# A change to a kernel

A Trainium2 kernel in raw Bass. Each change is traced through the code before it is run; then its result is given, and at the end why.

## The inputs

From the reference program:

~~~python
kernel_name = 'mk_lm_tower_d1_tok_ids1024_r4_67f6c7'
~~~

The reference program's inputs, by name, type and shape:

~~~text
x: int32 [64, 128]
L0_tok_domain_map: int32 [50257]
L0_tok_emb_table: float32 [50257, 256]
L0_tok_W_exp: float32 [8, 32, 256]
L0_tok_W_proj: float32 [8, 256, 32]
L0_attn_beta: float32 [16]
L0_attn_Wq: float32 [256, 256]
L0_attn_bq: float32 [256]
L0_attn_Wk: float32 [256, 256]
L0_attn_bk: float32 [256]
L0_attn_Wv: float32 [256, 256]
L0_attn_bv: float32 [256]
L0_attn_Wo: float32 [256, 256]
L0_attn_bo: float32 [256]
L0_ffn_Wg: float32 [256, 8]
L0_ffn_bg: float32 [8]
L0_ffn_We: float32 [256, 256]
L0_ffn_be: float32 [256]
~~~

## The kernel

This version passes the check below.

~~~python
import concourse.bass as bass
from concourse import mybir
from contextlib import ExitStack
FP32 = mybir.dt.float32
BF16 = mybir.dt.bfloat16
FP32R = mybir.dt.float32r
INT32 = mybir.dt.int32
ALU = mybir.AluOpType
ACT = mybir.ActivationFunctionType
AX = mybir.AxisListType
SEQ, BATCH = 64, 128
DIM = 256
VOCAB = 50257
N_DOM, EXPAND = 8, 32
HEADS, D_HEAD = 16, 16
DILATION = 4
N_EXP = 8
LN_EPS = 1e-5
TOKENS = SEQ * BATCH
TILE = 128
CHUNK = 2 * TILE
N_CHUNK = TOKENS // CHUNK
BLOCK = 32
BLOCKS = TILE // BLOCK
HALVES = DIM // 128
QUAD_HEADS = HEADS // 4
C_IDENT, C_MASK, C_SLOT, C_DOMAIN, C_END = 0, 128, 160, 164, 166
class Chunk:
    def __init__(self, offset, j=None):
        self.par = offset % 2
        self.quad = offset % 4
        self.k = offset if j is None else 4 * j + offset
        self.pair = offset // 2 if j is None else 2 * j + offset // 2
IDS_LAG, LAST_LAG = -2, 5
LOOP_FROM, LOOP_TO = 10, 30
def run_steps(engine, step):
    def peeled(n):
        step(lambda lag: Chunk(n - lag) if 0 <= n - lag < N_CHUNK else None)
    for n in range(LOOP_FROM):
        peeled(n)
    with engine.Fori(0, (LOOP_TO - LOOP_FROM) // 4) as j:
        for s in range(4):
            step(lambda lag: Chunk(LOOP_FROM + s - lag, j))
    for n in range(LOOP_TO, N_CHUNK + LAST_LAG):
        peeled(n)
def is_first(c):
    return isinstance(c.k, int) and c.k == 0
def wait_past(engine, sem, count):
    if not isinstance(count, int) or count > 0:
        engine.wait_ge(sem, count)
def at_most_all(count, per_chunk=1):
    return min(count, per_chunk * N_CHUNK) if isinstance(count, int) else count
def build_lm_tower(nc, ids, domain_map, emb_table, w_exp, w_proj, wq, wk, wv, wo, bo, wg, bg, we, be,
                   columns, consts, out):
    ctx = ExitStack()
    with ctx:
        def sb(name, shape, dt=FP32):
            return ctx.enter_context(nc.sbuf_tensor(name, shape, dt))
        def sem(name):
            return ctx.enter_context(nc.semaphore(name))
        const_sb = sb("const_sb", [128, C_END])
        ident = const_sb[:, C_IDENT:C_IDENT + 128]
        causal = const_sb[:, C_MASK:C_MASK + BLOCK]
        slot_mask = const_sb[:, C_SLOT:C_SLOT + 4]
        row_domain = const_sb[:, C_DOMAIN:C_DOMAIN + 2]
        ident_bf = sb("ident_bf", [128, 128], BF16)
        ones_bf = sb("ones_bf", [128, 128], BF16)
        w_exp_sb = sb("w_exp_sb", [128, HALVES, DIM])
        w_proj_sb = sb("w_proj_sb", [128, HALVES, DIM])
        wq_sb = sb("wq_sb", [128, HALVES, DIM])
        wk_sb = sb("wk_sb", [128, HALVES, DIM])
        wv_sb = sb("wv_sb", [128, HALVES, DIM])
        wo_sb = sb("wo_sb", [128, HALVES, DIM])
        wf_sb = sb("wf_sb", [128, HALVES, DIM + N_EXP])
        columns_sb = sb("columns_sb", [128, 4, HALVES])
        bq_sb, bk_sb, bv_sb, beta_sb = (columns_sb[:, n, :] for n in range(4))
        q_scale = sb("q_scale", [128, HALVES])
        q_bias = sb("q_bias", [128, HALVES])
        N_BIAS = 2 * DIM + N_EXP
        parts_of = {name: [sb(f"{name}_{part}", [128, HALVES, width], FP32R) for part in ("hi", "lo")]
                    for name, width in (("w_exp", DIM), ("w_proj", DIM), ("wq", DIM), ("wk", DIM), ("wv", DIM), ("wo", DIM), ("wf", DIM + N_EXP))}
        bias_row = sb("bias_row", [1, N_BIAS])
        bias_rest = sb("bias_rest", [1, N_BIAS])
        bias_rest2 = sb("bias_rest2", [1, N_BIAS])
        bo_sb = sb("bo_sb", [128, DIM])
        bias_parts = sb("bias_parts", [128, N_BIAS], BF16)
        minus_half = sb("minus_half", [128, 2])
        minus_one = sb("minus_one", [128, 2])
        eps = sb("eps", [128, 2])
        def pair(name, shape, dt=FP32):
            return [sb(f"{name}{p}", shape, dt) for p in range(2)]
        id_sb = pair("id_sb", [128, 2], INT32)
        dom_int = pair("dom_int", [128, 2], INT32)
        dom_bf = pair("dom_bf", [128, 2], BF16)
        def four(name, shape, dt=FP32):
            return [sb(f"{name}{p}", shape, dt) for p in range(4)]
        base = pair("base", [128, 2, DIM])
        base_hi = pair("base_hi", [128, HALVES, CHUNK], FP32R)
        base_lo = pair("base_lo", [128, HALVES, CHUNK], FP32R)
        dom_row = pair("dom_row", [128, CHUNK])
        expert_t = pair("expert_t", [128, HALVES, CHUNK])
        expert_hi = pair("expert_hi", [128, HALVES, CHUNK], FP32R)
        expert_lo = pair("expert_lo", [128, HALVES, CHUNK], FP32R)
        h1 = four("h1", [128, 2, DIM])
        h1_bo = four("h1_bo", [128, 2, DIM])
        xn1 = pair("xn1", [128, 2, DIM])
        xn1_hi = pair("xn1_hi", [128, HALVES, CHUNK], FP32R)
        xn1_lo = pair("xn1_lo", [128, HALVES, CHUNK], FP32R)
        q_t = pair("q_t", [128, HALVES, CHUNK])
        k_t = pair("k_t", [128, HALVES, CHUNK])
        k_slots = pair("k_slots", [128, HALVES, 4, CHUNK])
        v_diag = pair("v_diag", [128, 2, BLOCKS, 4, D_HEAD + 1, 4])
        scores = pair("scores", [128, 16, BLOCK])
        shifted = pair("shifted", [128, 16, BLOCK])
        probs = pair("probs", [128, 16, BLOCK])
        probs_t = [[sb(f"probs_t{p}{t}", [128, 16, BLOCK]) for t in range(2)] for p in range(2)]
        score_max = pair("score_max", [128, 16])
        prob_inv = pair("prob_inv", [128, 2, HEADS])
        context = pair("context", [128, 2, HEADS, D_HEAD])
        ctx_hi = pair("ctx_hi", [128, HALVES, CHUNK], FP32R)
        ctx_lo = pair("ctx_lo", [128, HALVES, CHUNK], FP32R)
        h2 = four("h2", [128, 2, DIM])
        xn2 = pair("xn2", [128, 2, DIM])
        xn2_hi = pair("xn2_hi", [128, HALVES, CHUNK], FP32R)
        xn2_lo = pair("xn2_lo", [128, HALVES, CHUNK], FP32R)
        out_sb = pair("out_sb", [128, 2, DIM])
        gate_max = pair("gate_max", [128, 2])
        gate_shift = pair("gate_shift", [128, 2, N_EXP])
        gate_exp = pair("gate_exp", [128, 2, N_EXP])
        gate_sum = pair("gate_sum", [128, 2])
        gate_best = pair("gate_best", [128, 2])
        ln = []
        for w in (1, 2):
            ln.append(dict(
                raw=pair(f"ln{w}_raw", [128, 2, 6]), stat=pair(f"ln{w}_stat", [128, 2, 2]),
                var=pair(f"ln{w}_var", [128, 2]), rstd=pair(f"ln{w}_rstd", [128, 2]),
                mr=pair(f"ln{w}_mr", [128, 2]), shift=pair(f"ln{w}_shift", [128, 2])))
        ps = ctx.enter_context(nc.psum_tensor("ps", [128, 8, 512], FP32))
        def halves(bank):
            return ps[:, bank, :].rearrange("p (a n) -> p a n", a=2)
        ps_ctx = ps[:, 0:2, 0:HEADS * (D_HEAD + 1)].rearrange("p t (m e) -> p t m e", m=HEADS)
        ps_bo = ps[:, 0, 0:DIM]
        ps_ctx_t, ps_xn2_t = halves(0), halves(1)
        ps_base_t, ps_attn = halves(2), halves(2)
        ps_k = halves(3)
        ps_scores = [ps[:, bank, :].rearrange("p (m t) -> p m t", t=BLOCK) for bank in (3, 2)]
        ps_ffn = ps[:, 4:6, 0:DIM + N_EXP]
        ps_dom, ps_expert = ps[:, 4, 0:CHUNK], halves(5)
        ps_v = halves(6)
        ps_wo_bv = ps[0:1, 6, 0:DIM]
        ps_q, ps_xn1_t, ps_tok = halves(7), halves(7), halves(7)
        s_consts, s_wexp, s_wproj, s_qkvw, s_wof, s_rows, s_columns = (
            sem(n) for n in ("consts_in", "wexp_in", "wproj_in", "qkv_weights_in", "wo_wffn_in", "bias_rows_in",
                             "columns_in"))
        s_passed = sem("passed")
        s_setup_v, s_setup_g, s_setup_a, s_setup_p = (sem(n) for n in ("setup_vector", "setup_pool", "setup_act",
                                                                       "setup_pe"))
        v_diag_cleared, weights_hi, weights_lo = (sem(n) for n in ("v_diag_cleared", "weights_hi", "weights_lo"))
        ids_in, base_in, dom_in, out_stored = ([sem(f"{n}{p}") for p in range(2)]
                                               for n in ("ids_in", "base_in", "dom_in", "out_stored"))
        dom_cast = sem("dom_cast")
        base_turned, dom_spread, expert_done, tok_done, xn1_turned = (
            sem(n) for n in ("base_turned", "dom_spread", "expert_done", "tok_done", "xn1_turned"))
        q_done, k_done, v_done, ctx_done, ctx_turned, attn_done, xn2_turned, ffn_done = (
            sem(n) for n in ("q_done", "k_done", "v_done", "ctx_done", "ctx_turned", "attn_done", "xn2_turned",
                             "ffn_done"))
        scores_done, scores_masked, max_done, scores_shifted, exp_done, probs_turned = (
                [sem(f"{n}{t}") for t in range(2)]
                for n in ("scores_done", "scores_masked", "max_done", "scores_shifted", "exp_done",
                          "probs_turned"))
        base_hi_saved, dom_saved, expert_hi_saved, xn1_saved, xn1_hi_saved, k_saved, q_saved, v_saved, ctx_hi_saved, xn2_saved, \
            xn2_hi_saved, gate_exp_done = (
                sem(n) for n in ("base_hi_saved", "dom_saved", "expert_hi_saved", "xn1_saved", "xn1_hi_saved", "k_saved", "q_saved",
                                 "v_saved", "ctx_hi_saved", "xn2_saved", "xn2_hi_saved", "gate_exp_done"))
        base_lo_saved, expert_masked, h1_saved, xn1_lo_saved, k_spread, inv_done, ctx_saved, ctx_lo_saved, h2_saved, xn2_lo_saved, gate_max_done, \
            gate_shifted, gate_sum_done, gate_ready, out_saved = (
                sem(n) for n in ("base_lo_saved", "expert_masked", "h1_saved", "xn1_lo_saved", "k_spread", "inv_done", "ctx_saved", "ctx_lo_saved",
                                 "h2_saved", "xn2_lo_saved", "gate_max_done", "gate_shifted", "gate_sum_done",
                                 "gate_ready", "out_saved"))
        ln_raw = [sem(f"ln{w}_raw_done") for w in (1, 2)]
        ln_stat = [sem(f"ln{w}_stat_done") for w in (1, 2)]
        expert_lo_saved, h1_bo_saved = sem("expert_lo_saved"), sem("h1_bo_saved")
        ln_var = [sem(f"ln{w}_var_done") for w in (1, 2)]
        ln_rstd = [sem(f"ln{w}_rstd_done") for w in (1, 2)]
        ln_mr = [sem(f"ln{w}_mr_done") for w in (1, 2)]
        ln_shift = [sem(f"ln{w}_shift_done") for w in (1, 2)]
        def stand_alone(engine, c):
            if not isinstance(c.k, int):
                engine.sem_inc(s_passed, 1)
        ids_by_chunk = ids.rearrange("(c p) t -> c p t", p=128)
        out_by_chunk = out.rearrange("(c t p) f -> c p t f", t=2, p=128)
        block = ctx.enter_context(nc.Block())
        @block.sync
        def _(sp):
            def load_ids(c):
                wait_past(sp, base_in[c.par], 32 * c.pair)
                wait_past(sp, dom_in[c.par], 32 * c.pair)
                stand_alone(sp, c)
                sp.dma_start(id_sb[c.par][:, :], ids_by_chunk[c.k]).then_inc(ids_in[c.par], 16)
            load_ids(Chunk(0))
            load_ids(Chunk(1))
            sp.dma_start(const_sb[:, :], consts).then_inc(s_consts, 16)
            sp.dma_start(columns_sb[:, :, :], columns).then_inc(s_columns, 16)
            sp.dma_start(w_exp_sb[:, :, :], w_exp.rearrange("(a p) m -> p a m", p=128)).then_inc(s_wexp, 16)
            sp.dma_start(w_proj_sb[:, :, :], w_proj.rearrange("(a p) m -> p a m", p=128)).then_inc(s_wproj, 16)
            sp.wait_ge(base_in[0], 32)
            for w, dst in ((wq, wq_sb), (wk, wk_sb), (wv, wv_sb)):
                sp.dma_start(dst[:, :, :], w.rearrange("(a p) m -> p a m", p=128)).then_inc(s_qkvw, 16)
            sp.dma_start(wo_sb[:, :, :], wo.rearrange("(a p) m -> p a m", p=128)).then_inc(s_wof, 16)
            sp.dma_start(wf_sb[:, :, 0:DIM], we.rearrange("(a p) m -> p a m", p=128)).then_inc(s_wof, 16)
            sp.dma_start(wf_sb[:, :, DIM:], wg.rearrange("(a p) m -> p a m", p=128)).then_inc(s_wof, 16)
            for b, at, n in ((bo, 0, DIM), (be, DIM, DIM), (bg, 2 * DIM, N_EXP)):
                sp.dma_start(bias_row[0:1, at:at + n], b.rearrange("(a n) -> a n", a=1)).then_inc(s_rows, 16)
            def step(chunk_of):
                if (c := chunk_of(IDS_LAG)) is not None:
                    load_ids(c)
                if (c := chunk_of(LAST_LAG)) is not None:
                    sp.wait_ge(out_saved, 2 * c.k + 2)
                    stand_alone(sp, c)
                    sp.dma_start(out_by_chunk[c.k], out_sb[c.par][:, :, :]).then_inc(out_stored[c.par], 16)
            run_steps(sp, step)
            for p in range(2):
                sp.wait_ge(out_stored[p], 16 * (N_CHUNK // 2))
        @block.gpsimd
        def _(pool):
            def gather(c):
                pool.wait_ge(ids_in[c.par], 16 * c.pair + 16)
                wait_past(pool, h1_saved, c.k - 1)
                wait_past(pool, dom_cast, c.k - 1)
                stand_alone(pool, c)
                for t in range(2):
                    pool.indirect_dma_start(base[c.par][:, t, :], None, emb_table,
                                            bass.IndirectOffsetOnAxis(id_sb[c.par][:, t:t + 1], 0))\
                        .then_inc(base_in[c.par], 16)
                for t in range(2):
                    pool.indirect_dma_start(dom_int[c.par][:, t:t + 1], None, domain_map,
                                            bass.IndirectOffsetOnAxis(id_sb[c.par][:, t:t + 1], 0))\
                        .then_inc(dom_in[c.par], 16)
            def cast_domains(c):
                pool.wait_ge(dom_in[c.par], 32 * c.pair + 32)
                wait_past(pool, dom_spread, c.k - 1)
                stand_alone(pool, c)
                pool.tensor_copy(dom_bf[c.par][:, :], dom_int[c.par][:, :]).then_inc(dom_cast, 1)
            def layernorm_scalars(w, c):
                L, p = ln[w], c.par
                pool.wait_ge(ln_stat[w], c.k + 1)
                wait_past(pool, xn1_saved if w == 0 else xn2_saved, c.k - 1)
                pool.tensor_tensor(L["var"][p][:, :], L["stat"][p][:, :, 1], eps[:, :], ALU.add)\
                    .then_inc(ln_var[w], 1)
                pool.wait_ge(ln_var[w], c.k + 1)
                pool.tensor_tensor(L["rstd"][p][:, :], L["var"][p][:, :], minus_half[:, :], ALU.pow)\
                    .then_inc(ln_rstd[w], 1)
                pool.wait_ge(ln_rstd[w], c.k + 1)
                pool.tensor_tensor(L["mr"][p][:, :], L["stat"][p][:, :, 0], L["rstd"][p][:, :], ALU.mult)\
                    .then_inc(ln_mr[w], 1)
                pool.wait_ge(ln_mr[w], c.k + 1)
                pool.tensor_tensor(L["shift"][p][:, :], L["mr"][p][:, :], minus_one[:, :], ALU.mult)\
                    .then_inc(ln_shift[w], 1)
            def save_expert_lo(c):
                pool.wait_ge(expert_hi_saved, c.k + 1)
                wait_past(pool, tok_done, c.k - 1)
                pool.tensor_tensor(expert_lo[c.par][:, :, :], expert_t[c.par][:, :, :],
                                   expert_hi[c.par][:, :, :].bitcast(FP32), ALU.subtract)\
                    .then_inc(expert_lo_saved, 1)
            def add_output_bias(c):
                pool.wait_ge(h1_saved, c.k + 1)
                if is_first(c):
                    pool.wait_ge(s_setup_a, 2)
                wait_past(pool, h2_saved, c.k - 3)
                pool.tensor_tensor(h1_bo[c.quad][:, :, :], h1[c.quad][:, :, :],
                                   bo_sb[:, :].unsqueeze(1).to_broadcast([128, 2, DIM]), ALU.add)\
                    .then_inc(h1_bo_saved, 1)
            def shift_scores(c, t):
                pool.wait_ge(max_done[t], c.k + 1)
                wait_past(pool, exp_done[t], c.k)
                pool.tensor_tensor(shifted[t][:, :, :], scores[t][:, :, :],
                                   score_max[t][:, :].unsqueeze(2).to_broadcast([128, 16, BLOCK]),
                                   ALU.subtract).then_inc(scores_shifted[t], 1)
            for tile, value in ((minus_half, -0.5), (minus_one, -1.0), (eps, LN_EPS)):
                pool.memset(tile[:, :], value).then_inc(s_setup_g, 1)
            pool.wait_ge(s_setup_g, 3)
            def step(chunk_of):
                if (c := chunk_of(4)) is not None:
                    shift_scores(c, 0)
                if (c := chunk_of(1)) is not None:
                    cast_domains(c)
                if (c := chunk_of(4)) is not None:
                    add_output_bias(c)
                    shift_scores(c, 1)
                if (c := chunk_of(2)) is not None:
                    layernorm_scalars(0, c)
                if (c := chunk_of(0)) is not None:
                    gather(c)
                if (c := chunk_of(1)) is not None:
                    save_expert_lo(c)
                if (c := chunk_of(5)) is not None:
                    layernorm_scalars(1, c)
            run_steps(pool, step)
        @block.scalar
        def _(act):
            act.wait_ge(s_columns, 16)
            act.activation(q_scale[:, :], beta_sb[:, :], ACT.Exp, scale=-1.0).then_inc(s_setup_a, 1)
            def round_weights(names, sbs, arrived, count):
                act.wait_ge(arrived, count)
                for name, w_sb in zip(names, sbs):
                    act.activation(parts_of[name][0][:, :, :], w_sb[:, :, :], ACT.Copy).then_inc(weights_hi, 1)
            round_weights(("w_exp",), (w_exp_sb,), s_wexp, 16)
            round_weights(("w_proj",), (w_proj_sb,), s_wproj, 16)
            def save_domains(c):
                act.wait_ge(dom_spread, c.k + 1)
                wait_past(act, expert_masked, c.k - 1)
                act.activation(dom_row[c.par][:, :], ps_dom, ACT.Copy).then_inc(dom_saved, 1)
            def normalise(w, c, src, dst, saved, turned):
                L, p = ln[w], c.par
                act.wait_ge(ln_shift[w], c.k + 1)
                wait_past(act, turned, c.k - 1)
                for t in range(2):
                    last = act.activation(dst[p][:, t, :], src[:, t, :], ACT.Identity,
                                          scale=L["rstd"][p][:, t:t + 1], bias=L["shift"][p][:, t:t + 1])
                last.then_inc(saved, 1)
            def save_hi(c, psum, hi, produced, saved, used):
                act.wait_ge(produced, c.k + 1)
                wait_past(act, used, c.k - 1)
                act.activation(hi[c.par][:, :, :], psum, ACT.Copy).then_inc(saved, 1)
            def save_expert_hi(c):
                act.wait_ge(expert_masked, c.k + 1)
                wait_past(act, tok_done, c.k - 1)
                act.activation(expert_hi[c.par][:, :, :], expert_t[c.par][:, :, :], ACT.Copy)\
                   .then_inc(expert_hi_saved, 1)
            def save_output_bias():
                act.wait_ge(s_setup_p, 2)
                act.activation(bo_sb[:, :], ps_bo, ACT.Copy).then_inc(s_setup_a, 1)
            def gate_exponentials(c):
                act.wait_ge(gate_shifted, c.k + 1)
                wait_past(act, gate_sum_done, c.k - 1)
                act.activation(gate_exp[c.par][:, :, :], gate_shift[c.par][:, :, :], ACT.Exp)\
                   .then_inc(gate_exp_done, 1)
            def save_k(c):
                act.wait_ge(k_done, c.k + 1)
                wait_past(act, k_spread, c.k - 1)
                for a in range(HALVES):
                    last = act.activation(k_t[c.par][:, a, :], ps_k[:, a, :], ACT.Identity,
                                          bias=bk_sb[:, a:a + 1])
                last.then_inc(k_saved, 1)
            def save_q(c):
                act.wait_ge(q_done, c.k + 1)
                if is_first(c):
                    act.wait_ge(s_setup_v, 3)
                for t in range(2):
                    wait_past(act, scores_done[t], c.k - 1)
                for a in range(HALVES):
                    last = act.activation(q_t[c.par][:, a, :], ps_q[:, a, :], ACT.Identity,
                                          scale=q_scale[:, a:a + 1], bias=q_bias[:, a:a + 1])
                last.then_inc(q_saved, 1)
            def save_v_diagonal(c):
                act.wait_ge(v_done, c.k + 1)
                wait_past(act, ctx_done, c.k - 1)
                if isinstance(c.k, int) and c.k < 2:
                    act.wait_ge(v_diag_cleared, 2 * c.k + 2)
                for b in range(BLOCKS):
                    for u in range(4):
                        last = act.activation(v_diag[c.par][32 * u:32 * u + 32, :, b, u, 0:D_HEAD, :],
                                              ps_v[32 * b:32 * b + 32, :, 64 * u:64 * u + 64]
                                              .rearrange("p t (d i) -> p t d i", i=4), ACT.Copy)
                last.then_inc(v_saved, 1)
            def exponentials(c, t):
                act.wait_ge(scores_shifted[t], c.k + 1)
                wait_past(act, probs_turned[t], c.k)
                act.activation(probs[t][:, :, :], shifted[t][:, :, :], ACT.Exp).then_inc(exp_done[t], 1)
            def step(chunk_of):
                if (c := chunk_of(5)) is not None:
                    normalise(1, c, h2[c.quad], xn2, xn2_saved, xn2_turned)
                if (c := chunk_of(2)) is not None:
                    save_k(c)
                if (c := chunk_of(0)) is not None:
                    save_hi(c, ps_base_t, base_hi, base_turned, base_hi_saved, expert_done)
                if (c := chunk_of(4)) is not None:
                    save_hi(c, ps_ctx_t, ctx_hi, ctx_turned, ctx_hi_saved, attn_done)
                if (c := chunk_of(0)) is not None:
                    save_domains(c)
                    if is_first(c):
                        round_weights(("wq", "wk", "wv"), (wq_sb, wk_sb, wv_sb), s_qkvw, 16 * 3)
                if (c := chunk_of(5)) is not None:
                    save_hi(c, ps_xn2_t, xn2_hi, xn2_turned, xn2_hi_saved, ffn_done)
                if (c := chunk_of(3)) is not None:
                    exponentials(c, 0)
                    exponentials(c, 1)
                if (c := chunk_of(2)) is not None:
                    save_q(c)
                if (c := chunk_of(1)) is not None:
                    normalise(0, c, h1[c.quad], xn1, xn1_saved, xn1_turned)
                if (c := chunk_of(0)) is not None:
                    save_expert_hi(c)
                if (c := chunk_of(1)) is not None:
                    save_hi(c, ps_xn1_t, xn1_hi, xn1_turned, xn1_hi_saved, v_done)
                if (c := chunk_of(2)) is not None:
                    save_v_diagonal(c)
                if (c := chunk_of(5)) is not None:
                    gate_exponentials(c)
                if (c := chunk_of(1)) is not None:
                    if is_first(c):
                        round_weights(("wo", "wf"), (wo_sb, wf_sb), s_wof, 16 * 3)
                if (c := chunk_of(2)) is not None:
                    if is_first(c):
                        save_output_bias()
            run_steps(act, step)
        @block.vector
        def _(dve):
            dve.wait_ge(s_consts, 16)
            dve.tensor_copy(ident_bf[:, :], ident)
            dve.memset(ones_bf[:, :], 1.0)
            dve.memset(bias_parts[:, :], 0.0).then_inc(s_setup_v, 1)
            dve.wait_ge(s_setup_a, 1)
            dve.tensor_scalar(q_scale[:, :], q_scale[:, :], float(D_HEAD) ** -0.5, None, ALU.mult)\
               .then_inc(s_setup_v, 1)
            dve.wait_ge(s_setup_v, 2)
            dve.tensor_tensor(q_bias[:, :], bq_sb[:, :], q_scale[:, :], ALU.mult).then_inc(s_setup_v, 1)
            def split_biases():
                dve.wait_ge(s_setup_p, 1)
                dve.wait_ge(s_rows, 16 * 3)
                dve.tensor_tensor(bias_row[0:1, 0:DIM], ps_wo_bv, bias_row[0:1, 0:DIM], ALU.add)\
                   .then_inc(s_setup_v, 1)
                dve.wait_ge(s_setup_v, 4)
                dve.tensor_copy(bias_parts[0:1, :], bias_row[0:1, :]).then_inc(s_setup_v, 1)
                dve.wait_ge(s_setup_v, 5)
                dve.tensor_tensor(bias_rest[0:1, :], bias_row[0:1, :], bias_parts[0:1, :], ALU.subtract)\
                   .then_inc(s_setup_v, 1)
                dve.wait_ge(s_setup_v, 6)
                dve.tensor_copy(bias_parts[32:33, :], bias_rest[0:1, :])
                dve.tensor_copy(bias_row[0:1, :].bitcast(BF16)[:, 0:N_BIAS], bias_rest[0:1, :])\
                   .then_inc(s_setup_v, 1)
                dve.wait_ge(s_setup_v, 7)
                dve.tensor_tensor(bias_rest2[0:1, :], bias_rest[0:1, :],
                                  bias_row[0:1, :].bitcast(BF16)[:, 0:N_BIAS], ALU.subtract)\
                   .then_inc(s_setup_v, 1)
                dve.wait_ge(s_setup_v, 8)
                dve.tensor_copy(bias_parts[64:65, :], bias_rest2[0:1, :]).then_inc(s_setup_v, 1)
            def split_weights(names, sbs, done_before):
                for n, (name, w_sb) in enumerate(zip(names, sbs)):
                    hi, lo = parts_of[name]
                    dve.wait_ge(weights_hi, done_before + n + 1)
                    dve.tensor_tensor(lo[:, :, :], w_sb[:, :, :], hi[:, :, :].bitcast(FP32), ALU.subtract)\
                       .then_inc(weights_lo, 1)
            def clear_v_diagonal(p):
                dve.memset(v_diag[p][:, :, :, :, :, :], 0.0).then_inc(v_diag_cleared, 1)
                dve.wait_ge(v_diag_cleared, 2 * p + 1)
                for u in range(4):
                    last = dve.memset(v_diag[p][32 * u:32 * u + 32, :, :, u, D_HEAD, :], 1.0)
                last.then_inc(v_diag_cleared, 1)
            clear_v_diagonal(0)
            split_weights(("w_exp",), (w_exp_sb,), 0)
            def save_lo(c, psum, hi, lo, hi_saved, saved, used):
                dve.wait_ge(hi_saved, c.k + 1)
                wait_past(dve, used, c.k - 1)
                dve.tensor_tensor(lo[c.par][:, :, :], psum, hi[c.par][:, :, :].bitcast(FP32), ALU.subtract)\
                   .then_inc(saved, 1)
            def statistics(w, c, src):
                L, p = ln[w], c.par
                dve.wait_ge(h1_saved if w == 0 else h2_saved, c.k + 1)
                wait_past(dve, ln_shift[w], c.k - 1)
                for t in range(2):
                    last = dve.bn_stats(L["raw"][p][:, t, :], src[:, t, :])
                last.then_inc(ln_raw[w], 1)
                dve.wait_ge(ln_raw[w], c.k + 1)
                stand_alone(dve, c)
                for t in range(2):
                    last = dve.bn_aggr(L["stat"][p][:, t, :], L["raw"][p][:, t, :])
                last.then_inc(ln_stat[w], 1)
            def mask_experts(c):
                dve.wait_ge(expert_done, c.k + 1)
                dve.wait_ge(dom_saved, c.k + 1)
                wait_past(dve, expert_lo_saved, c.k - 1)
                for a in range(HALVES):
                    last = dve.scalar_tensor_tensor(expert_t[c.par][:, a, :], dom_row[c.par][:, :],
                                                    row_domain[:, a:a + 1], ps_expert[:, a, :],
                                                    ALU.is_equal, ALU.mult)
                last.then_inc(expert_masked, 1)
            def first_residual(c):
                dve.wait_ge(tok_done, c.k + 1)
                dve.wait_ge(base_in[c.par], 32 * c.pair + 32)
                wait_past(dve, xn1_saved, c.k - 3)
                wait_past(dve, h1_bo_saved, c.k - 3)
                dve.scalar_tensor_tensor(h1[c.quad][:, :, :], ps_tok, 0.1, base[c.par][:, :, :],
                                         ALU.mult, ALU.add).then_inc(h1_saved, 1)
            def second_residual(c):
                dve.wait_ge(attn_done, c.k + 1)
                dve.wait_ge(h1_bo_saved, c.k + 1)
                wait_past(dve, xn2_saved, c.k - 3)
                wait_past(dve, out_saved, 2 * c.k - 6)
                dve.tensor_tensor(h2[c.quad][:, :, :], ps_attn, h1_bo[c.quad][:, :, :], ALU.add)\
                   .then_inc(h2_saved, 1)
            def spread_k(c):
                dve.wait_ge(k_saved, c.k + 1)
                for t in range(2):
                    wait_past(dve, scores_done[t], c.k - 1)
                for i in range(4):
                    last = dve.tensor_scalar(k_slots[c.par][:, :, i, :], k_t[c.par][:, :, :],
                                             slot_mask[:, i:i + 1], None, ALU.mult)
                last.then_inc(k_spread, 1)
            def mask_scores(c, t):
                dve.wait_ge(scores_done[t], c.k + 1)
                wait_past(dve, scores_shifted[t], c.k)
                dve.tensor_tensor(scores[t][:, :, :], ps_scores[t],
                                  causal.unsqueeze(1).to_broadcast([128, 16, BLOCK]), ALU.add)\
                   .then_inc(scores_masked[t], 1)
            def take_max(c, t):
                dve.wait_ge(scores_masked[t], c.k + 1)
                dve.tensor_reduce(score_max[t][:, :], scores[t][:, :, :], AX.X, ALU.max)\
                   .then_inc(max_done[t], 1)
            def turn_probs(c, t):
                dve.wait_ge(exp_done[t], c.k + 1)
                wait_past(dve, ctx_done, c.k - 1)
                dve.transpose(probs_t[c.par][t][:, :, :], probs[t][:, :, :]).then_inc(probs_turned[t], 1)
            def divide_context(c):
                dve.wait_ge(ctx_done, c.k + 1)
                wait_past(dve, ctx_turned, c.k - 1)
                dve.reciprocal(prob_inv[c.par][:, :, :], ps_ctx[:, :, :, D_HEAD]).then_inc(inv_done, 1)
                dve.wait_ge(inv_done, c.k + 1)
                dve.tensor_tensor(context[c.par][:, :, :, :], ps_ctx[:, :, :, 0:D_HEAD],
                                  prob_inv[c.par][:, :, :].unsqueeze(3).to_broadcast([128, 2, HEADS, D_HEAD]),
                                  ALU.mult).then_inc(ctx_saved, 1)
            def shift_gate(c):
                dve.wait_ge(ffn_done, c.k + 1)
                wait_past(dve, gate_exp_done, c.k - 1)
                dve.tensor_reduce(gate_max[c.par][:, :], ps_ffn[:, :, DIM:], AX.X, ALU.max)\
                   .then_inc(gate_max_done, 1)
                dve.wait_ge(gate_max_done, c.k + 1)
                dve.tensor_tensor(gate_shift[c.par][:, :, :], ps_ffn[:, :, DIM:],
                                  gate_max[c.par][:, :].unsqueeze(2).to_broadcast([128, 2, N_EXP]),
                                  ALU.subtract).then_inc(gate_shifted, 1)
            def best_probability(c):
                dve.wait_ge(gate_exp_done, c.k + 1)
                wait_past(dve, out_saved, 2 * c.k - 2)
                dve.tensor_reduce(gate_sum[c.par][:, :], gate_exp[c.par][:, :, :], AX.X, ALU.add)\
                   .then_inc(gate_sum_done, 1)
                dve.wait_ge(gate_sum_done, c.k + 1)
                dve.reciprocal(gate_best[c.par][:, :], gate_sum[c.par][:, :]).then_inc(gate_ready, 1)
            def final_residual(c):
                dve.wait_ge(gate_ready, c.k + 1)
                wait_past(dve, out_stored[c.par], 16 * c.pair)
                for t in range(2):
                    dve.scalar_tensor_tensor(out_sb[c.par][:, t, :], ps_ffn[:, t, 0:DIM],
                                             gate_best[c.par][:, t:t + 1], h2[c.quad][:, t, :],
                                             ALU.mult, ALU.add).then_inc(out_saved, 1)
            def step(chunk_of):
                if (c := chunk_of(0)) is not None:
                    save_lo(c, ps_base_t, base_hi, base_lo, base_hi_saved, base_lo_saved, expert_done)
                if (c := chunk_of(4)) is not None:
                    save_lo(c, ps_ctx_t, ctx_hi, ctx_lo, ctx_hi_saved, ctx_lo_saved, attn_done)
                if (c := chunk_of(2)) is not None:
                    spread_k(c)
                if (c := chunk_of(3)) is not None:
                    turn_probs(c, 0)
                if (c := chunk_of(5)) is not None:
                    save_lo(c, ps_xn2_t, xn2_hi, xn2_lo, xn2_hi_saved, xn2_lo_saved, ffn_done)
                if (c := chunk_of(3)) is not None:
                    turn_probs(c, 1)
                if (c := chunk_of(0)) is not None:
                    if is_first(c):
                        split_weights(("w_proj",), (w_proj_sb,), 1)
                    mask_experts(c)
                    if is_first(c):
                        split_weights(("wq", "wk", "wv"), (wq_sb, wk_sb, wv_sb), 2)
                if (c := chunk_of(4)) is not None:
                    second_residual(c)
                if (c := chunk_of(2)) is not None:
                    mask_scores(c, 0)
                if (c := chunk_of(1)) is not None:
                    save_lo(c, ps_xn1_t, xn1_hi, xn1_lo, xn1_hi_saved, xn1_lo_saved, v_done)
                if (c := chunk_of(4)) is not None:
                    statistics(1, c, h2[c.quad])
                if (c := chunk_of(5)) is not None:
                    shift_gate(c)
                if (c := chunk_of(2)) is not None:
                    take_max(c, 0)
                if (c := chunk_of(5)) is not None:
                    best_probability(c)
                if (c := chunk_of(3)) is not None:
                    divide_context(c)
                if (c := chunk_of(2)) is not None:
                    mask_scores(c, 1)
                    take_max(c, 1)
                if (c := chunk_of(5)) is not None:
                    final_residual(c)
                if (c := chunk_of(0)) is not None:
                    first_residual(c)
                    statistics(0, c, h1[c.quad])
                    if is_first(c):
                        clear_v_diagonal(1)
                if (c := chunk_of(1)) is not None:
                    if is_first(c):
                        split_weights(("wo", "wf"), (wo_sb, wf_sb), 5)
                        split_biases()
            run_steps(dve, step)
        @block.tensor
        def _(pe):
            def turn(src, dst, sem_done):
                for a in range(HALVES):
                    for t in range(2):
                        last = pe.transpose(dst[:, a, t * TILE:(t + 1) * TILE],
                                            src[:, t, a * 128:(a + 1) * 128], ident)
                last.then_inc(sem_done, 1)
            def features_out(dst, weight, src_hi, src_lo, sem_done):
                w_hi, w_lo = weight
                passes = ((w_hi, src_hi), (w_hi, src_lo), (w_lo, src_hi))
                for m in range(HALVES):
                    for a in range(HALVES):
                        for n, (w, src) in enumerate(passes):
                            last = pe.matmul(dst[:, m, :], w[:, a, m * 128:(m + 1) * 128], src[:, a, :],
                                             start=(a == 0 and n == 0), stop=(a == HALVES - 1 and n == 2))
                last.then_inc(sem_done, 1)
            def tokens_out(dst, weight, src_hi, src_lo, sem_done, bias=None):
                w_hi, w_lo = weight
                passes = ((src_hi, w_hi), (src_hi, w_lo), (src_lo, w_hi))
                for t in range(2):
                    for a in range(HALVES):
                        for n, (src, w) in enumerate(passes):
                            last = pe.matmul(dst[:, t, :], src[:, a, t * TILE:(t + 1) * TILE], w[:, a, :],
                                             start=(a == 0 and n == 0),
                                             stop=(a == HALVES - 1 and n == 2 and bias is None))
                    if bias is not None:
                        last = pe.matmul(dst[:, t, :], ones_bf[:, :], bias, start=False, stop=True)
                last.then_inc(sem_done, 1)
            def turn_base(c):
                if is_first(c):
                    pe.wait_ge(s_consts, 16)
                pe.wait_ge(base_in[c.par], 32 * c.pair + 32)
                wait_past(pe, base_lo_saved, c.k)
                wait_past(pe, scores_masked[1], c.k - 2)
                wait_past(pe, h2_saved, c.k - 4)
                turn(base[c.par], ps_base_t, base_turned)
            def spread_domains(c):
                if is_first(c):
                    pe.wait_ge(s_setup_v, 1)
                pe.wait_ge(dom_cast, c.k + 1)
                wait_past(pe, dom_saved, c.k)
                wait_past(pe, out_saved, 2 * c.k - 10)
                for t in range(2):
                    last = pe.matmul(ps_dom[:, t * TILE:(t + 1) * TILE],
                                     dom_bf[c.par][:, t:t + 1].to_broadcast([128, 128]), ident_bf[:, :],
                                     start=True, stop=True)
                last.then_inc(dom_spread, 1)
            def expert_product(c):
                if is_first(c):
                    pe.wait_ge(weights_lo, 1)
                pe.wait_ge(base_lo_saved, c.k + 1)
                wait_past(pe, expert_masked, c.k)
                wait_past(pe, out_saved, 2 * c.k - 10)
                features_out(ps_expert, parts_of["w_exp"], base_hi[c.par], base_lo[c.par], expert_done)
            def token_projection(c):
                if is_first(c):
                    pe.wait_ge(weights_lo, 2)
                pe.wait_ge(expert_lo_saved, c.k + 1)
                wait_past(pe, h1_saved, c.k)
                wait_past(pe, q_saved, c.k - 1)
                wait_past(pe, xn1_lo_saved, c.k)
                tokens_out(ps_tok, parts_of["w_proj"], expert_hi[c.par], expert_lo[c.par], tok_done)
            def turn_xn1(c):
                pe.wait_ge(xn1_saved, c.k + 1)
                wait_past(pe, xn1_lo_saved, c.k)
                wait_past(pe, q_saved, c.k)
                pe.wait_ge(h1_saved, c.k + 1)
                turn(xn1[c.par], ps_xn1_t, xn1_turned)
            def k_product(c):
                if is_first(c):
                    pe.wait_ge(weights_lo, 5)
                pe.wait_ge(xn1_lo_saved, c.k + 1)
                wait_past(pe, k_saved, c.k)
                wait_past(pe, scores_masked[0], c.k)
                features_out(ps_k, parts_of["wk"], xn1_hi[c.par], xn1_lo[c.par], k_done)
            def q_product(c):
                pe.wait_ge(xn1_lo_saved, c.k + 1)
                wait_past(pe, q_saved, c.k)
                pe.wait_ge(h1_saved, at_most_all(c.k + 2))
                features_out(ps_q, parts_of["wq"], xn1_hi[c.par], xn1_lo[c.par], q_done)
            def v_product(c):
                if is_first(c):
                    pe.wait_ge(s_setup_v, 4)
                pe.wait_ge(xn1_lo_saved, c.k + 1)
                wait_past(pe, v_saved, c.k)
                tokens_out(ps_v, parts_of["wv"], xn1_hi[c.par], xn1_lo[c.par], v_done)
            def score_product(c, t):
                pe.wait_ge(q_saved, c.k + 1)
                pe.wait_ge(k_spread, c.k + 1)
                wait_past(pe, scores_masked[t], c.k)
                if t == 0:
                    pe.wait_ge(k_saved, c.k + 1)
                else:
                    pe.wait_ge(base_lo_saved, at_most_all(c.k + 3))
                    wait_past(pe, h2_saved, c.k - 1)
                stand_alone(pe, c)
                for b in range(BLOCKS):
                    cols = slice(t * TILE + b * BLOCK, t * TILE + (b + 1) * BLOCK)
                    for u in range(4):
                        rows = slice(64 * (u % 2), 64 * (u % 2) + 64)
                        last = pe.matmul(ps_scores[t][32 * u:32 * u + 32, 4 * b:4 * b + 4, :],
                                         q_t[c.par][rows, u // 2, cols],
                                         k_slots[c.par][rows, u // 2, :, cols], start=True, stop=True)
                last.then_inc(scores_done[t], 1)
            def context_product(c):
                if is_first(c):
                    pe.wait_ge(s_setup_a, 2)
                pe.wait_ge(v_saved, c.k + 1)
                for t in range(2):
                    pe.wait_ge(probs_turned[t], c.k + 1)
                wait_past(pe, ctx_saved, c.k)
                wait_past(pe, ctx_lo_saved, c.k)
                wait_past(pe, xn2_lo_saved, c.k - 1)
                for t in range(2):
                    for i in range(4):
                        for b in range(BLOCKS):
                            last = pe.matmul(ps_ctx[32 * b:32 * b + 32, t, 4 * i:4 * i + 4, :],
                                             probs_t[c.par][t][:, 4 * b + i, :],
                                             v_diag[c.par][:, t, b, :, :, i], start=True, stop=True)
                last.then_inc(ctx_done, 1)
            def turn_context(c):
                pe.wait_ge(ctx_saved, c.k + 1)
                wait_past(pe, ctx_lo_saved, c.k)
                turn(context[c.par][:, :, :, :].rearrange("p t m d -> p t (m d)"), ps_ctx_t, ctx_turned)
            def output_product(c):
                if is_first(c):
                    pe.wait_ge(weights_lo, 6)
                pe.wait_ge(ctx_lo_saved, c.k + 1)
                wait_past(pe, h2_saved, c.k)
                pe.wait_ge(scores_masked[1], at_most_all(c.k + 2))
                pe.wait_ge(base_lo_saved, at_most_all(c.k + 5))
                tokens_out(ps_attn, parts_of["wo"], ctx_hi[c.par], ctx_lo[c.par], attn_done)
            def turn_xn2(c):
                pe.wait_ge(xn2_saved, c.k + 1)
                wait_past(pe, xn2_lo_saved, c.k)
                pe.wait_ge(ctx_saved, at_most_all(c.k + 2))
                turn(xn2[c.par], ps_xn2_t, xn2_turned)
            def feed_forward(c):
                if is_first(c):
                    pe.wait_ge(weights_lo, 7)
                pe.wait_ge(xn2_lo_saved, c.k + 1)
                wait_past(pe, out_saved, 2 * c.k)
                pe.wait_ge(dom_saved, at_most_all(c.k + 6))
                pe.wait_ge(expert_masked, at_most_all(c.k + 6))
                tokens_out(ps_ffn, parts_of["wf"], xn2_hi[c.par], xn2_lo[c.par], ffn_done,
                           bias_parts[:, DIM:])
            def add_up_v_bias():
                pe.wait_ge(s_columns, 16)
                pe.wait_ge(s_wof, 16 * 3)
                for a in range(HALVES):
                    last = pe.matmul(ps_wo_bv, bv_sb[:, a:a + 1], wo_sb[:, a, :],
                                     start=(a == 0), stop=(a == HALVES - 1))
                last.then_inc(s_setup_p, 1)
            def spread_output_bias():
                pe.wait_ge(s_setup_v, 9)
                pe.matmul(ps_bo, ones_bf[:, :], bias_parts[:, 0:DIM], start=True, stop=True)\
                  .then_inc(s_setup_p, 1)
            def step(chunk_of):
                if (c := chunk_of(2)) is not None:
                    k_product(c)
                if (c := chunk_of(1)) is not None:
                    token_projection(c)
                if (c := chunk_of(4)) is not None:
                    turn_context(c)
                if (c := chunk_of(5)) is not None:
                    turn_xn2(c)
                if (c := chunk_of(0)) is not None:
                    turn_base(c)
                if (c := chunk_of(2)) is not None:
                    v_product(c)
                if (c := chunk_of(0)) is not None:
                    spread_domains(c)
                if (c := chunk_of(2)) is not None:
                    q_product(c)
                if (c := chunk_of(4)) is not None:
                    output_product(c)
                if (c := chunk_of(0)) is not None:
                    expert_product(c)
                if (c := chunk_of(2)) is not None:
                    score_product(c, 0)
                if (c := chunk_of(1)) is not None:
                    turn_xn1(c)
                if (c := chunk_of(5)) is not None:
                    feed_forward(c)
                if (c := chunk_of(3)) is not None:
                    context_product(c)
                if (c := chunk_of(2)) is not None:
                    score_product(c, 1)
                if (c := chunk_of(1)) is not None:
                    if is_first(c):
                        add_up_v_bias()
                if (c := chunk_of(2)) is not None:
                    if is_first(c):
                        spread_output_bias()
            run_steps(pe, step)
def lay_out_constants():
    import numpy as np
    c = np.zeros((128, C_END), np.float32)
    p = np.arange(128)
    c[:, C_IDENT:C_IDENT + 128] = np.eye(128)
    query, key = (p % BLOCK)[:, None], np.arange(BLOCK)[None, :]
    seen = (query // 16 == key // 16) & (key <= query)
    c[:, C_MASK:C_MASK + BLOCK] = np.where(seen, 0.0, -1e30)
    c[:, C_SLOT:C_SLOT + 4] = (p // D_HEAD % 4)[:, None] == np.arange(4)[None, :]
    c[:, C_DOMAIN:C_DOMAIN + 2] = (p[:, None] + 128 * np.arange(2)[None, :]) // EXPAND
    return c
def kernel(**inputs):
    import numpy as np
    import concourse.bacc as bacc
    from concourse.bass_utils import run_bass_kernel_spmd
    a = {k: np.asarray(v) for k, v in inputs.items()}
    order = a["x"].reshape(SEQ // DILATION, DILATION, BATCH).transpose(2, 1, 0).reshape(N_CHUNK, 2, 128)
    in_ctx_order = a["L0_attn_Wo"].T.reshape(4, 4, D_HEAD, DIM).transpose(1, 0, 2, 3).reshape(DIM, DIM)
    bv_in_ctx_order = a["L0_attn_bv"].reshape(4, 4, D_HEAD).transpose(1, 0, 2).reshape(DIM)
    wv_in_quad_order = a["L0_attn_Wv"].T.reshape(DIM, 4, 4, D_HEAD).transpose(0, 1, 3, 2).reshape(DIM, DIM)
    per_feature = [a["L0_attn_bq"], a["L0_attn_bk"], bv_in_ctx_order, np.repeat(a["L0_attn_beta"], D_HEAD)]
    arrays = {
        "ids": order.transpose(0, 2, 1).reshape(N_CHUNK * 128, 2),
        "domain_map": a["L0_tok_domain_map"].reshape(VOCAB, 1),
        "emb_table": a["L0_tok_emb_table"],
        "w_exp": a["L0_tok_W_exp"].reshape(DIM, DIM).T,
        "w_proj": a["L0_tok_W_proj"].transpose(0, 2, 1).reshape(DIM, DIM),
        "wq": a["L0_attn_Wq"].T, "wk": a["L0_attn_Wk"].T, "wv": wv_in_quad_order, "wo": in_ctx_order,
        "columns": np.stack([x.reshape(HALVES, 128).T for x in per_feature], 1),
        "bo": a["L0_attn_bo"],
        "wg": a["L0_ffn_Wg"], "bg": a["L0_ffn_bg"], "we": a["L0_ffn_We"], "be": a["L0_ffn_be"],
        "consts": lay_out_constants(),
    }
    arrays = {k: np.ascontiguousarray(v) for k, v in arrays.items()}
    nc = bacc.Bacc("TRN2", target_bir_lowering=False, num_devices=1)
    args = {k: nc.dram_tensor(k, v.shape, mybir.dt.from_np(v.dtype), kind="ExternalInput").ap()
            for k, v in arrays.items()}
    out = nc.dram_tensor("out", (TOKENS, DIM), FP32, kind="ExternalOutput").ap()
    build_lm_tower(nc, out=out, **args)
    r = run_bass_kernel_spmd(nc, [arrays], core_ids=[0])
    got = np.asarray(r.results[0]["out"])
    return got.reshape(BATCH, DILATION, SEQ // DILATION, DIM).transpose(2, 1, 0, 3).reshape(SEQ, BATCH, DIM)
~~~

## The check

Each version is built for the chip and then run in the instruction-level simulator with its race detector on. The run must end, and the outputs must be finite and agree with the reference within bounds. A version can fail by a data race, a semaphore race, a deadlock, NaN or inf, wrong values, a read of memory that it has not written, or a refusal by the build. The simulator fills memory that was never written with NaN and refuses most reads of bytes that still belong to an earlier tile.

## Change 1, to the kernel above

~~~diff
--- before.py
+++ after.py
@@ -139,7 +139,7 @@
         def halves(bank):
             return ps[:, bank, :].rearrange("p (a n) -> p a n", a=2)
         ps_ctx = ps[:, 0:2, 0:HEADS * (D_HEAD + 1)].rearrange("p t (m e) -> p t m e", m=HEADS)
-        ps_bo = ps[:, 0, 0:DIM]
+        ps_bo, ps_wo_bv = ps[:, 0, 0:DIM], ps[0:1, 1, 0:DIM]
         ps_ctx_t, ps_xn2_t = halves(0), halves(1)
         ps_base_t, ps_attn = halves(2), halves(2)
         ps_k = halves(3)
@@ -147,7 +147,6 @@
         ps_ffn = ps[:, 4:6, 0:DIM + N_EXP]
         ps_dom, ps_expert = ps[:, 4, 0:CHUNK], halves(5)
         ps_v = halves(6)
-        ps_wo_bv = ps[0:1, 6, 0:DIM]
         ps_q, ps_xn1_t, ps_tok = halves(7), halves(7), halves(7)
         s_consts, s_wexp, s_wproj, s_qkvw, s_wof, s_rows, s_columns = (
             sem(n) for n in ("consts_in", "wexp_in", "wproj_in", "qkv_weights_in", "wo_wffn_in", "bias_rows_in",
@@ -395,14 +394,14 @@
                     save_hi(c, ps_xn1_t, xn1_hi, xn1_turned, xn1_hi_saved, v_done)
                 if (c := chunk_of(2)) is not None:
                     save_v_diagonal(c)
+                if (c := chunk_of(3)) is not None:
+                    if is_first(c):
+                        save_output_bias()
                 if (c := chunk_of(5)) is not None:
                     gate_exponentials(c)
                 if (c := chunk_of(1)) is not None:
                     if is_first(c):
                         round_weights(("wo", "wf"), (wo_sb, wf_sb), s_wof, 16 * 3)
-                if (c := chunk_of(2)) is not None:
-                    if is_first(c):
-                        save_output_bias()
             run_steps(act, step)
         @block.vector
         def _(dve):
@@ -585,9 +584,10 @@
                 if (c := chunk_of(0)) is not None:
                     first_residual(c)
                     statistics(0, c, h1[c.quad])
+                if (c := chunk_of(1)) is not None:
                     if is_first(c):
                         clear_v_diagonal(1)
-                if (c := chunk_of(1)) is not None:
+                if (c := chunk_of(2)) is not None:
                     if is_first(c):
                         split_weights(("wo", "wf"), (wo_sb, wf_sb), 5)
                         split_biases()
@@ -674,8 +674,6 @@
                 pe.wait_ge(h1_saved, at_most_all(c.k + 2))
                 features_out(ps_q, parts_of["wq"], xn1_hi[c.par], xn1_lo[c.par], q_done)
             def v_product(c):
-                if is_first(c):
-                    pe.wait_ge(s_setup_v, 4)
                 pe.wait_ge(xn1_lo_saved, c.k + 1)
                 wait_past(pe, v_saved, c.k)
                 tokens_out(ps_v, parts_of["wv"], xn1_hi[c.par], xn1_lo[c.par], v_done)
@@ -778,15 +776,14 @@
                 if (c := chunk_of(5)) is not None:
                     feed_forward(c)
                 if (c := chunk_of(3)) is not None:
+                    if is_first(c):
+                        spread_output_bias()
                     context_product(c)
                 if (c := chunk_of(2)) is not None:
                     score_product(c, 1)
                 if (c := chunk_of(1)) is not None:
                     if is_first(c):
                         add_up_v_bias()
-                if (c := chunk_of(2)) is not None:
-                    if is_first(c):
-                        spread_output_bias()
             run_steps(pe, step)
 def lay_out_constants():
     import numpy as np
~~~

### Trace

1. Hunks in order.
   - `ps_wo_bv` moves from bank 6 to partition 0 of bank 1, beside `ps_bo` in bank 0.
   - The old bank 6 line goes.
   - ACT: `save_output_bias()` (waits `s_setup_p` 2, raises `s_setup_a` to 2) moves from the end of step n=2 to step n=3, after `save_v_diagonal`.
   - DVE: `clear_v_diagonal(1)` moves from step 0 to step 1; `split_weights(("wo","wf"))` and `split_biases()` move from step 1 to step 2.
   - PE: `v_product` loses `wait_ge(s_setup_v, 4)`.
   - PE: `spread_output_bias()` moves from the end of step 2 to step 3, before `context_product(0)`.

2. Bank 1: who else uses it while the bias product lives there? PE writes `ps_wo_bv` at the end of step 1, and DVE reads it in `split_biases` after `s_setup_p` 1. The next writers of bank 1 are `context_product(0)` in step 3 and later `turn_xn2`. `spread_output_bias` waits `s_setup_v` 9 ahead of `context_product(0)`, and the read of `ps_wo_bv` carries increment 4 of that semaphore. Reader and writer are ordered; partition 0 is also a legal start.

3. Bank 6: does dropping `s_setup_v` 4 leave something open? `ps_v` now has the bank to itself, and its earlier contents are guarded by `wait_past(pe, v_saved, c.k)`. The `wv` parts are covered by `k_product`, which precedes it on PE and waits `weights_lo` 5. Closed.

4. `clear_v_diagonal(1)` in DVE step 1: `save_v_diagonal` of chunk 1 runs in ACT step 3 and waits `v_diag_cleared` 4. The internal wait is `2 * p + 1` = 3, reached from 2 by its own memset. Chunk 0 needs 2, raised in setup. Closed.

5. `split_weights` for wo and wf in DVE step 2: `weights_hi` 6 and 7 come from ACT step 1. The consumers, `output_product(0)` and `feed_forward(0)`, wait `weights_lo` 6 and 7 in PE steps 4 and 5. `split_biases` needs `s_setup_p` 1, given at the end of PE step 1. Nothing circular on DVE.

6. `save_output_bias` is the only source of `s_setup_a` 2. Who waits for it? Two places: `context_product(0)` on PE and `add_output_bias(0)` on Pool, by `if is_first(c): pool.wait_ge(s_setup_a, 2)`. Pool runs the latter in its step 4, which issues `shift_scores(c, 0)`, `cast_domains` of chunk 3, then `add_output_bias(c)`, then `shift_scores(c, 1)`. So for chunk 0, `scores_shifted[1]` reaches 1 only after `s_setup_a` is 2.

7. What stands ahead of `save_output_bias` on ACT in step 3? In issue order: `save_k(1)`, base hi of chunk 3, `save_domains` of chunk 3, `exponentials(c, 0)` and `exponentials(c, 1)` for chunk 0, `save_q(1)`, `normalise(0, ...)` of chunk 2, `save_expert_hi`, xn1 hi, `save_v_diagonal(1)`, and only then the moved call. `exponentials(c, 1)` begins with `act.wait_ge(scores_shifted[t], c.k + 1)`, that is `scores_shifted[1]` ≥ 1.

8. Could Pool supply that count some other way? The only increment is `.then_inc(scores_shifted[t], 1)` in `shift_scores`, and Pool's t=1 call lies behind the wait of step 6. Each engine runs one instruction stream, so neither wait is overtaken. ACT waits for Pool's `shift_scores(0, 1)`; Pool waits for ACT's `save_output_bias`. The cycle is closed with no timing in it. Before the edit, `save_output_bias` ended ACT step 2, ahead of these exponentials.

9. PE is caught as well. `score_product(1, 0)` in step 3 waits `q_saved` 2, from `save_q(1)`, which follows `exponentials(0, 1)` on ACT. `spread_output_bias` follows that product and `turn_xn1(2)`, which needs `xn1_saved` 3 from the same stalled ACT step. Hence `s_setup_p` 2 is not produced either. DVE stops at `turn_probs(0, 1)` on `exp_done[1]`.

10. Do engines actually get that far? Pool's step 3 needs `h1_saved` 2, `ln_stat` 2 and `expert_hi_saved` 3, all given by step 2 work. `max_done[0]` 1 comes from DVE step 2, whose `split_biases` comes afterwards and is free of ACT step 3. Nothing stops earlier, and steps 2 to 4 left no race before the stall.

11. Forecast: the bank move, the dropped wait and the DVE moves hold. The delayed `save_output_bias` puts `s_setup_a` 2 behind `scores_shifted[1]` 1, which itself needs `s_setup_a` 2. A hang in the first chunk is certain on every schedule.

Verdict before the run: it deadlocks (chance of passing: 2 in 100).

### Result

The version deadlocked.

~~~text
DeadlockException: Deadlock detected!
simulate(): machine quiescent with 11 timeline(s) still parked — deadlock:
  Core 0: ACT waits for PL, PL waits for ACT.
  The program has branches, so an instruction said to be still to come may never run.
  Core 0: ACT is stuck at I-1142 (Activation, kernel.py:368): scores_shifted1 (Sem144) is 0 and must be >= 1. PL I-336 (TensorTensor, kernel.py:275) would add 1, but comes 1 instruction after I-334, where PL is stuck; 15 more instructions would add to it.
  Core 0: PL is stuck at I-334 (TensorTensor, kernel.py:269): setup_act (Sem110) is 1 and must be >= 2. ACT I-1175 (Activation, kernel.py:331) would add 1, but comes 27 instructions after I-1142, where ACT is stuck.
  Core 0: DVE is stuck at I-2200 (StreamTranspose, kernel.py:512): exp_done1 (Sem146) is 0 and must be >= 1. ACT I-1142 (Activation, kernel.py:368) would add 1, but ACT is stuck at it; 15 more instructions would add to it.
  Core 0: PE is stuck at I-3784 (EventSemaphore, just before kernel.py:694): q_saved (Sem
~~~

## Trying a fix

Steps 6 to 8 found it: ACT I-1142 waits for `scores_shifted1`, Pool I-334 for `setup_act` 2. Pool's `layernorm_scalars(0, c)` for chunk 2 also feeds ACT and PE ahead of the bias calls, so `add_output_bias` must follow both; one Pool reorder does that.

~~~diff
--- before.py
+++ after.py
@@ -285,8 +285,9 @@
                     cast_domains(c)
                 if (c := chunk_of(4)) is not None:
+                    shift_scores(c, 1)
+                if (c := chunk_of(2)) is not None:
+                    layernorm_scalars(0, c)
+                if (c := chunk_of(4)) is not None:
                     add_output_bias(c)
-                    shift_scores(c, 1)
-                if (c := chunk_of(2)) is not None:
-                    layernorm_scalars(0, c)
                 if (c := chunk_of(0)) is not None:
                     gather(c)
~~~

Pool now supplies `scores_shifted[1]` 1 and `ln_shift[0]` 3 before waiting for `s_setup_a` 2, so ACT and PE reach their step 3 bias calls, while DVE's step 2 supplies `s_setup_v` 9. Nothing before those calls needs the later `gather(4)` or `save_expert_lo(3)`. `second_residual` still waits for `h1_bo_saved`. The risk is a lost ordering that came only through Pool's order; the printed waits appear to cover the shared buffers. Chance of passing: 92 in 100.

The patched version passed the check.

The pass confirms that the reordered Pool step ends the hang; no chip run was made. The patch cures the cycle and keeps the whole change. It gives up the earlier place of `add_output_bias` in every step. The try's "must follow both" is too strong: with Pool untouched, `save_output_bias()` could go ahead of ACT's exponentials and `spread_output_bias()` ahead of `score_product(1, 0)` on PE.

## Why change 1 failed

The rule comes from the code: a wait cannot be met by an increment queued behind a wait that depends on it. Before the change, `save_output_bias()` ended ACT step 2 and `spread_output_bias()` ended PE step 2, ahead of ACT's wait for `scores_shifted[1]` and PE's wait for `q_saved` 2. A chip would hang too (not run): the Trainium skill's page "Debugging Trainium Hangs" lists unsatisfiable waits first among kernel-level causes.

The trace in hindsight. The forecast was right, and steps 6 to 8 decided it. Step 9 also names rightly where DVE and PE stop.

Step 10 is inexact in "all given by step 2 work": `h1_saved` 2 and `ln_stat` 2 belong to chunk 1, so `first_residual` and `statistics` give them in DVE step 1; `expert_hi_saved` 3 does come from step 2, on ACT. The conclusion there stands, since all three precede the stall.

The result confirms that nothing stopped earlier. The patched version shows no `ps_wo_bv` race in bank 1 and no harm from the dropped `s_setup_v` wait under the checker.

To carry over. When work that raises a semaphore is moved later in an engine's stream, list every wait on that semaphore that needs the moved increment, and check that no wait now ahead of the work on its own engine, or ahead of its producer on another, depends on an increment queued behind one of those waits.
